# Conditioned transformer with six local-attention layers and an fp4-quantized feed-forward

A Trainium2 kernel in raw Bass, and a series of changes to it. Each change is traced through the code, then its result is given.

The kernel keeps 2048 tokens (8 sequences of 256) feature-major in SBUF and runs a first attention block, six layers of windowed attention with a gated feed-forward, a second attention block and a feed-forward on fp4-rounded values. Five engine programs run side by side: the sync engine loads weights, TensorE forms all products in the eight PSUM banks, ScalarE evaluates activations, VectorE and Pool do the elementwise work. Inside an attention phase, `steps` issues each compute engine's stages as a software pipeline over 8 head pairs and 8 sequences, and counting semaphores order producers and consumers. Between phases, `barrier` makes every engine drain and wait until all five have arrived. In the local layers the query and key projections are formed as three F32R products of a high and a low part of weights and tokens.

## The inputs

The reference program's inputs, by name, type and shape:

~~~text
L0_attn_x: float32 [8, 256, 128]
L0_attn_Wq: float32 [16, 64, 128]
L0_attn_Wk: float32 [16, 64, 128]
L0_attn_Wv: float32 [16, 64, 128]
L0_attn_Wo: float32 [128, 1024]
L0_attn_bo: float32 [128]
L0_ffn_Wqkv: float32 [6, 128, 3072]
L0_ffn_q_scale: float32 [6, 64]
L0_ffn_k_scale: float32 [6, 64]
L0_ffn_Wo: float32 [6, 1024, 128]
L0_ffn_ln_g: float32 [6, 128]
L0_ffn_ln_b: float32 [6, 128]
L0_ffn_W1: float32 [6, 128, 682]
L0_ffn_b1: float32 [6, 682]
L0_ffn_W2: float32 [6, 341, 128]
L0_ffn_b2: float32 [6, 128]
L0_c: float32 [8, 128]
L0_wmod: float32 [128, 768]
L1_attn_Wq: float32 [128, 1024]
L1_attn_Wk: float32 [128, 1024]
L1_attn_Wv: float32 [128, 1024]
L1_attn_Wo: float32 [1024, 128]
L1_ffn_w_gate: float32 [352, 128]
L1_ffn_w_up: float32 [352, 128]
L1_ffn_w_down: float32 [128, 352]
L1_c: float32 [8, 128]
L1_wmod: float32 [128, 768]
~~~

## The kernel

This version passes the check below. Parts that the changes do not touch are left out, as marked.

~~~python
from contextlib import ExitStack
import numpy as np
import concourse.bass as bass
from concourse import mybir
ALU = mybir.AluOpType
ACT = mybir.ActivationFunctionType
AX = mybir.AxisListType
F32 = mybir.dt.float32
F32R = mybir.dt.float32r
BF16 = mybir.dt.bfloat16
P = 128
B, S = 8, 256
T = B * S
DH = 64
PAIRS = 8
INNER = PAIRS * P
DEPTH = 6
WIN = 32
FI = 341
FCH = [(0, 128), (128, 128), (256, FI - 256)]
QI = 352
QCH = [(0, 128), (128, 128), (256, QI - 256)]
CH = 512
NCH = T // CH
SC0 = float(np.float32(1.0) / np.float32(0.04))
LN_EPS = 1e-5
NSCALE, NFLOOR, NBIAS = float(2.0 ** 24), float(2.0 ** -62), float(12 * np.log(2.0))
MASKED = -1.0e30
BIG = float(np.finfo(np.float32).max)
FIRST = 8
C_G, C_B, C_B2, C_B1A, C_B1G, C_QS, C_QSR, C_KS, C_KSR, NV = 0, 1, 2, 3, 6, 9, 10, 11, 12, 13
class Chain:
    def __init__(self, e, sem, base):
        self.e, self.sem, self.base, self.n = e, sem, base, 0
    def __call__(self, instruction):
        self.n += 1
        instruction.then_inc(self.sem, 1)
        self.e.wait_ge(self.sem, self.base + self.n)
def build(nc, xT, cT, wmod, bo, w0, w1, wl, f1, f2, cols, tabs, mask, mats, wgu, wd, out):
    ctx = ExitStack()
    with ctx:
        def sb(name, shape, dt=F32):
            return ctx.enter_context(nc.sbuf_tensor(name, shape, dt))
        def sem(name):
            return ctx.enter_context(nc.semaphore(name))
        X = sb("X", [P, T])
        R = sb("R", [P, T])
        H = sb("H", [P, T])
        WB = sb("WB", [P, 4 * INNER])
        WS = sb("WS", [P, 4 * INNER])
        WH = sb("WH", [P, 4 * INNER], F32R)
        WL = sb("WL", [P, 4 * INNER], F32R)
        WA = sb("WA", [P, 2 * INNER])
        W1 = sb("W1", [P, 2 * FI])
        W2 = sb("W2", [P, 3, P])
        CO = sb("CO", [P, DEPTH * NV])
        TAB = sb("TAB", [P, 4, S])
        LT = sb("LT", [P, 4, S])
        MSK = sb("MSK", [P, 256])
        MSKB = sb("MSKB", [P, 256], BF16)
        MAT = sb("MAT", [P, 3, P])
        IDB = sb("IDB", [P, P], BF16)
        CT = sb("CT", [P, 2, B])
        CE = sb("CE", [P, 2, B])
        CR = sb("CR", [P, 2, B])
        WM = sb("WM", [P, 2, 6 * P])
        MOD = sb("MOD", [P, 2, 6, B])
        MT = sb("MT", [P, 2, 2, 2, B])
        BO = sb("BO", [P, 2])
        KC = sb("KC", [P, 4])
        xs = sb("xs", [P, S])
        xh = sb("xh", [P, S], F32R)
        xl = sb("xl", [P, S], F32R)
        xc = sb("xc", [P, T])
        xq = sb("xq", [P, T])
        t1, t2, sq = (v.rearrange("p (a n) -> p a n", a=2)
                      for v in (xc[:, 0:1024], xc[:, 1024:2048], xq[:, 0:1024]))
        rl = sb("rl", [P, 2, 260])
        rn = sb("rn", [P, 2, 260])
        k1 = sb("k1", [P, 2, S])
        qz = sb("qz", [P, 2, 2, S])
        kT = sb("kT", [P, 2, WIN + S])
# ... lines 83 to 85 left out
        LIM = sb("LIM", [P, 16])
# ... lines 87 to 94 left out
        SH = sb("SH", [P, 6 * 1024])
        def share(at, *shape):
            names = "abcd"[:len(shape)]
            return SH[:, at:at + int(np.prod(shape))].rearrange(
                f"p ({' '.join(names)}) -> p {' '.join(names)}", **dict(zip(names, shape)))
# ... lines 100 to 107 left out
        WG = sb("WG", [P, 3, 2, P])
        WD = sb("WD", [P, QI])
        NQ = 6 * P
# ... lines 111 to 113 left out
        FX = WA
# ... lines 115 to 119 left out
        WGT = share(8 * S, 2, QI)
        WDT = share(8 * S + 2 * QI, 3, P)
        PS = ctx.enter_context(nc.psum_tensor("PS", [P, 8, 512], F32))
        s_in = sem("s_in")
        s_wb = sem("s_wb")
        s_ws = sem("s_ws")
        s_split = sem("s_split")
        s_hi = sem("s_hi")
        s_wa = sem("s_wa")
        s_wf = sem("s_wf")
        s_wq = sem("s_wq")
        s_out = sem("s_out")
        s_pass = sem("s_pass")
        s_bar = sem("s_bar")
        s_v = sem("s_v")
# ... lines 135 to 213 left out
        COUNTERS = [f_ge, f_gu, f_hg, f_res, f_y, g_av, g_d, g_exp, g_mx,
# ... lines 215 to 221 left out
        ONES, MEAN, IDN = MAT[:, 0, :], MAT[:, 1, :], MAT[:, 2, :]
        def wait_apart(e, sem, value):
            e.wait_ge(sem, value)
            e.sem_inc(s_pass, 1)
        def barrier(e, k):
            e.drain().then_inc(s_bar, 1)
            wait_apart(e, s_bar, (k + 1) * 5)
        LAYER0 = 4
        AFTER = LAYER0 + 3 * DEPTH
        def ln_dve(e, call, src, dst, shift, affine):
            c0 = call * NCH
            if shift:
                for c in range(NCH):
                    for hb in range(2):
                        a = c * CH + hb * S
                        e.tensor_copy(xq[0:DH, a:a + S], src[0:DH, a:a + S])
                        e.memset(xq[DH:P, a:a + 1], 0.0)
                        i = e.tensor_copy(xq[DH:P, a + 1:a + S], src[DH:P, a:a + S - 1])
                    i.then_inc(n_x, 1)
            for c in range(NCH):
                a = c * CH
                e.wait_ge(n_mu, FIRST + c0 + (c + 1))
                e.tensor_tensor(xc[:, a:a + CH], (xq if shift else src)[:, a:a + CH], PS[:, c, :],
                                ALU.subtract).then_inc(n_xc, 1)
            for c in range(NCH):
                a = c * CH
                e.wait_ge(n_rs, FIRST + c0 + (c + 1))
                e.tensor_tensor(xc[:, a:a + CH], xc[:, a:a + CH], xq[:, a:a + CH],
                                ALU.mult).then_inc(n_xn, 1)
                e.wait_ge(n_xn, FIRST + c0 + (c + 1))
                for hb in range(2):
                    g, o = affine(2 * c + hb)
                    e.tensor_scalar(dst[:, a + hb * S:a + hb * S + S], xc[:, a + hb * S:a + hb * S + S],
                                    g, o, ALU.mult, ALU.add)
        def ln_pe(e, call, src, shift, shifts):
            c0 = call * NCH
            for c in range(NCH):
                a = c * CH
                if shift:
                    e.wait_ge(n_x, FIRST + shifts * NCH + (c + 1))
                e.matmul(PS[:, c, :], MEAN, (xq if shift else src)[:, a:a + CH],
                         start=True, stop=True).then_inc(n_mu, 1)
            for c in range(NCH):
                e.wait_ge(n_sq, FIRST + c0 + (c + 1))
                e.matmul(PS[:, 4 + c, :], MEAN, xq[:, c * CH:(c + 1) * CH],
                         start=True, stop=True).then_inc(n_var, 1)
        def ln_act(e, call):
            c0 = call * NCH
            for c in range(NCH):
                a = c * CH
                e.wait_ge(n_xc, FIRST + c0 + (c + 1))
                e.activation(xq[:, a:a + CH], xc[:, a:a + CH], ACT.Square).then_inc(n_sq, 1)
            for c in range(NCH):
                a = c * CH
                e.wait_ge(n_var, FIRST + c0 + (c + 1))
                e.activation(xq[:, a:a + CH], PS[:, 4 + c, :], ACT.Ln, bias=KC[:, 2:3]).then_inc(n_ln, 1)
                e.wait_ge(n_ln, FIRST + c0 + (c + 1))
                e.activation(xq[:, a:a + CH], xq[:, a:a + CH], ACT.Exp, scale=-0.5).then_inc(n_rs, 1)
        NS = PAIRS
        def steps(e, base, stages, NS=PAIRS, B=B):
            last = max(lag for _, lag in stages)
            for s in range(NS):
                for stage, lag in stages:
                    if s >= lag:
                        stage(s - lag, base + (s - lag), 0)
            with e.Fori(1, B) as b:
                for s in range(NS):
                    for stage, lag in stages:
                        stage((s - lag) % NS, base + b * NS + (s - lag), b - 1 if s < lag else b)
            for s in range(NS, NS + last):
                for stage, lag in stages:
                    if s - lag < NS:
                        stage(s - lag, base + ((B - 1) * NS + s - lag), B - 1)
        HPV = INNER
        def local_pe(e, l):
            wait_apart(e, s_wa, (l + 1) * 16)
            wait_apart(e, s_split, l + 1)
            def exact(out, w):
                e.matmul(out, WH[:, w:w + P], xh[:, :], start=True, stop=False)
                e.matmul(out, WL[:, w:w + P], xh[:, :], start=False, stop=False)
                return e.matmul(out, WH[:, w:w + P], xl[:, :], start=False, stop=True)
            def project(t, n, b):
                p = t % 2
                if t == 0:
                    e.wait_ge(s_xs, FIRST + (l * B + b + 1) * 4)
                e.wait_ge(s_t1, FIRST + n - 1)
                w = t * 512
                exact(PS[:, p, 0:S], w)
                exact(PS[:, p, S:2 * S], w + P).then_inc(s_qk, 1)
            def project_more(t, n, b):
                w = t * 512
                e.wait_ge(s_t2, FIRST + n)
                exact(PS[:, 2, 0:S], w + 2 * P)
                exact(PS[:, 2, S:2 * S], w + 3 * P).then_inc(s_rot, 1)
                e.wait_ge(s_vev, FIRST + n)
                for j in range(2):
                    i = e.matmul(PS[:, 5, j * P:(j + 1) * P], xs[:, j * P:(j + 1) * P],
                                 WA[:, t * P:(t + 1) * P],
                                 start=True, stop=True)
                i.then_inc(s_vp, 1)
            def norms(t, n, b):
                p = t % 2
                e.wait_ge(s_sq, FIRST + n + 1)
                e.wait_ge(s_ln, FIRST + n)
                e.matmul(PS[:, 3, 0:S], ONES, sq[:, p, S:2 * S], start=True, stop=True)
                for j in range(2):
                    i = e.matmul(PS[:, 3, S + 2 * j:S + 2 * j + 2], sq[:, p, j * P:(j + 1) * P],
                                 MAT[:, 0, 0:P:DH], start=True, stop=True)
                i.then_inc(s_ssq, 1)
# ... lines 331 to 346 left out
            def values(t, n, b):
                p = t % 2
                e.wait_ge(s_pt, FIRST + n + 1)
                e.wait_ge(s_oev, FIRST + n)
                for h in range(2):
                    o = PS[h * DH:(h + 1) * DH, 6, :]
                    e.matmul(o[:, 0:S], vb[:, t, 0, h * DH:(h + 1) * DH], pt[:, p, 0, h, :],
                             start=True, stop=False, skip_group_check=True)
                    i = e.matmul(o[:, P:S], vb[:, t, 1, h * DH:(h + 1) * DH],
                                 pt[:, p, 1, h, 0:P], start=False, stop=True, skip_group_check=True)
                i.then_inc(s_av, 1)
            def project_out(t, n, b):
                p = t % 2
                e.wait_ge(s_oev, FIRST + n + 1)
                if t == 0:
                    e.wait_ge(s_res, FIRST + l * B + b)
                i = e.matmul(PS[:, 7, 0:S], WA[:, HPV + t * P:HPV + (t + 1) * P], ot[:, p, :],
                             start=(t == 0), stop=(t == NS - 1))
                i.then_inc(s_wo, 1)
            steps(e, l * (B * NS), [(values, 6), (project, 0), (project_more, 0), (scores, 2),
                                    (norms, 0), (project_out, 7)])
        def local_act(e, l):
            def squares(t, n, b):
                p = t % 2
                e.wait_ge(s_qk, FIRST + n + 1)
                e.wait_ge(s_ssq, FIRST + n - 1)
                e.activation(sq[:, p, :], PS[:, p, :], ACT.Square).then_inc(s_sq, 1)
            def evac_v(t, n, b):
                e.wait_ge(s_vp, FIRST + n + 1)
                e.wait_ge(s_av, FIRST + n - 7)
                e.activation(vb[:, t, :, :], PS[:, 5, 0:2 * P].rearrange("p (j d) -> p j d", j=2),
                             ACT.Copy).then_inc(s_vev, 1)
            def norms(t, n, b):
                p = t % 2
                e.wait_ge(s_ssq, FIRST + n + 1)
                e.wait_ge(s_rn, FIRST + n)
                e.activation(rl[:, p, :], PS[:, 3, 0:260], ACT.Ln, bias=KC[:, 0:1],
                             scale=NSCALE).then_inc(s_ln, 1)
                e.wait_ge(s_ln, FIRST + n + 1)
                e.wait_ge(s_kn, FIRST + n - 1)
                e.activation(rn[:, p, :], rl[:, p, :], ACT.Exp, bias=KC[:, 1:2],
                             scale=-0.5).then_inc(s_rn, 1)
# ... lines 389 to 398 left out
            def evac(t, n, b):
                p = t % 2
                e.wait_ge(s_av, FIRST + n + 1)
                e.wait_ge(s_wo, FIRST + n - 1)
                e.activation(ot[:, p, :], PS[:, 6, 0:S], ACT.Copy).then_inc(s_oev, 1)
            steps(e, l * (B * NS), [(evac, 7), (norms, 1), (exps, 3), (squares, 0), (evac_v, 0)])
        def local_dve(e, l, lv, lt_base):
            for i, col in enumerate((C_QS, C_KS, C_QSR, C_KSR)):
                k = e.tensor_scalar(LT[:, i, :], TAB[:, i, :], CO[:, bass.ds(lv + col, 1)], None, ALU.mult)
            k.then_inc(s_v, 1)
            wait_apart(e, s_v, lt_base + l + 1)
            def tokens(t, n, b):
                if t == 0:
                    e.wait_ge(s_vp, FIRST + n)
                    e.tensor_copy(xs[0:DH, :], R[0:DH, bass.ds(b * S, S)]).then_inc(s_xs, 1)
                    e.tensor_copy(xs[DH:P, 1:S], R[DH:P, bass.ds(b * S, S - 1)]).then_inc(s_xs, 1)
                    e.wait_ge(s_xs, FIRST + (l * B + b) * 4 + 2)
                    e.tensor_copy(xh[:, :], xs[:, :]).then_inc(s_xs, 1)
                    e.wait_ge(s_xs, FIRST + (l * B + b) * 4 + 3)
                    e.tensor_tensor(xl[:, :], xs[:, :], xh[:, :], ALU.subtract).then_inc(s_xs, 1)
            def rotary(t, n, b):
                p = t % 2
                e.wait_ge(s_sq, FIRST + n + 1)
                e.wait_ge(s_add, FIRST + n - 1)
                e.tensor_tensor(t1[:, p, :], PS[:, p, :], LT[:, 0:2, :].rearrange("p a n -> p (a n)"),
                                ALU.mult).then_inc(s_t1, 1)
            def rotary_more(t, n, b):
                p = t % 2
                e.wait_ge(s_rot, FIRST + n + 1)
                e.tensor_tensor(t2[:, p, :], PS[:, 2, :], LT[:, 2:4, :].rearrange("p a n -> p (a n)"),
                                ALU.mult).then_inc(s_t2, 1)
            def keys(t, n, b):
                p = t % 2
                e.wait_ge(s_rn, FIRST + n + 1)
                e.wait_ge(s_exp, FIRST + n - 3)
                e.tensor_scalar(rq[:, t % 4, :], rn[:, p, S:S + 4], 1e12, None, ALU.min)
                e.wait_ge(s_add, FIRST + n + 1)
                e.wait_ge(s_sc, FIRST + n - 1)
                e.scalar_tensor_tensor(out=kT[:, p, WIN:], in0=rn[:, p, 0:S], scalar=1e12,
                                       in1=k1[:, p, :], op0=ALU.min, op1=ALU.mult).then_inc(s_kn, 1)
            def maxima(t, n, b):
                p = t % 2
                e.wait_ge(s_sc, FIRST + n + 1)
                e.tensor_reduce(mx[:, p, 0:4], PS[:, 4, 0:256].rearrange("p (g k) -> p g k", g=4),
                                AX.X, ALU.max).then_inc(s_mx, 1)
                e.wait_ge(s_mx, FIRST + n + 1)
                e.wait_ge(s_exp, FIRST + n - 1)
                e.scalar_tensor_tensor(out=nb[:, p, :], in0=mx[:, p, 0:4], scalar=-1.0,
                                       in1=rq[:, t % 4, :], op0=ALU.mult, op1=ALU.mult).then_inc(s_nb, 1)
            def sums(t, n, b):
                p = t % 2
                e.wait_ge(s_exp, FIRST + n + 1)
                e.wait_ge(s_pn, FIRST + n - 1)
                e.reciprocal(rs[:, p, 0:4], sm[:, p, 0:4]).then_inc(s_rs, 1)
            def turn(t, n, b):
                p = t % 2
                e.wait_ge(s_pn, FIRST + n + 1)
# ... lines 456 to 462 left out
                e.transpose(pt[P - WIN:P, p, 0, :, P:P + WIN],
                            v[0:WIN, 1, :, 0, :]).then_inc(s_pt, 1)
            def residual(t, n, b):
                if t == NS - 1:
                    e.wait_ge(s_wo, FIRST + n + 1)
                    e.tensor_tensor(R[:, bass.ds(b * S, S)], PS[:, 7, 0:S], R[:, bass.ds(b * S, S)],
                                    ALU.add).then_inc(s_res, 1)
            steps(e, l * (B * NS), [(tokens, 0), (sums, 4), (maxima, 3), (turn, 5), (rotary, 0),
                                    (rotary_more, 0), (keys, 1), (residual, 7)])
        def local_pool(e, l):
            def add(t, n, b):
                p = t % 2
                e.wait_ge(s_t1, FIRST + n + 1)
                e.wait_ge(s_t2, FIRST + n + 1)
                e.wait_ge(s_kn, FIRST + n - 1)
                e.wait_ge(s_sc, FIRST + n - 1)
                e.tensor_tensor(k1[:, p, :], t1[:, p, S:], t2[:, p, S:], ALU.add).then_inc(s_pl, 1)
                for h in range(2):
                    r = slice(h * DH, (h + 1) * DH)
                    i = e.tensor_tensor(qz[r, p, h, :], t1[r, p, 0:S], t2[r, p, 0:S], ALU.add)
                    if h == 0:
                        i.then_inc(s_pl, 1)
                        e.wait_ge(s_pl, FIRST + 2 * n + 2)
                i.then_inc(s_add, 1)
                e.wait_ge(s_add, FIRST + n + 1)
            def divide(t, n, b):
                p = t % 2
                e.wait_ge(s_rs, FIRST + n + 1)
                e.wait_ge(s_pt, FIRST + n - 1)
                e.tensor_tensor(pn[:, p, 0:256].rearrange("p (g k) -> p g k", g=4),
                                pe_[:, p, 0:256].rearrange("p (g k) -> p g k", g=4),
                                rs[:, p, 0:4].rearrange("p (g o) -> p g o", o=1)
                                .broadcast_to([P, 4, 64]), ALU.mult).then_inc(s_pn, 1)
            steps(e, l * (B * NS), [(add, 1), (divide, 4)])
        def block_pe(e, k):
            e.wait_ge(s_wb, (k + 1) * 16)
            def project(t, n, b):
                if t == 0:
                    e.wait_ge(g_xs, FIRST + k * B + b + 1)
                e.wait_ge(g_qev, FIRST + n)
                e.matmul(PS[:, 0, 0:S], WB[:, t * P:(t + 1) * P], xs[:, :], start=True, stop=True)
                e.matmul(PS[:, 0, S:2 * S], WB[:, INNER + t * P:INNER + (t + 1) * P], xs[:, :],
                         start=True, stop=True).then_inc(g_qk, 1)
                e.wait_ge(g_vev, FIRST + n)
                for j in range(2):
                    i = e.matmul(PS[:, 1, j * P:(j + 1) * P], xs[:, j * P:(j + 1) * P],
                                 WB[:, 2 * INNER + t * P:2 * INNER + (t + 1) * P],
                                 start=True, stop=True)
                i.then_inc(g_vp, 1)
            def scores(t, n, b):
                p = t % 2
                e.wait_ge(g_qev, FIRST + n + 1)
                e.wait_ge(g_d, FIRST + n)
                for j in range(2):
                    for h in range(2):
                        i = e.matmul(PS[:, 2 + j, h * S:(h + 1) * S], qz[:, p, h, j * P:(j + 1) * P],
                                     kT[:, p, WIN:], start=True, stop=True)
                i.then_inc(g_sc, 1)
            def turn(t, n, b):
                p = t % 2
                e.wait_ge(g_pn, FIRST + n + 1)
# ... lines 524 to 543 left out
            def project_out(t, n, b):
                p = t % 2
                e.wait_ge(g_oev, FIRST + n + 1)
                if t == 0:
                    e.wait_ge(g_res, FIRST + k * B + b)
                i = e.matmul(PS[:, 7, 0:S], WB[:, 3 * INNER + t * P:3 * INNER + (t + 1) * P],
                             ot[:, p, :], start=(t == 0), stop=(t == NS - 1))
                i.then_inc(g_wo, 1)
# ... lines 552 to 581 left out
            def evac_pt(t, n, b):
                p = t % 2
                e.wait_ge(g_tp, FIRST + n + 1)
                e.wait_ge(g_av, FIRST + n - 1)
                e.activation(pt[:, p, 0, :, :].rearrange("p a n -> p (a n)"), PS[:, 4, :],
                             ACT.Copy).then_inc(g_pta, 1)
                if k:
                    e.activation(pt[:, p, 1, :, :].rearrange("p a n -> p (a n)"), PS[:, 5, :],
                                 ACT.Copy).then_inc(g_ptv, 1)
            def evac_o(t, n, b):
                p = t % 2
                e.wait_ge(g_av, FIRST + n + 1)
                e.wait_ge(g_wo, FIRST + n - 1)
                e.activation(ot[:, p, :], PS[:, 6, 0:S], ACT.Copy).then_inc(g_oev, 1)
            def tokens(t, n, b):
                if t == 0:
                    e.wait_ge(g_vp, FIRST + n)
                    e.activation(xs[:, :], H[:, bass.ds(b * S, S)], ACT.Copy).then_inc(g_xs, 1)
            steps(e, k * (B * NS), [(tokens, 0), (evac_o, 8), (evac_pt, 6), (exps, 3), (evac_qkv, 0)])
        def block_dve(e, k):
            SOFT, WGHT = (2, 2), (0, 2)
# ... lines 603 to 648 left out
            def evac_pt(t, n, b):
                p = t % 2
                e.wait_ge(g_tp, FIRST + n + 1)
                e.wait_ge(g_av, FIRST + n - 1)
                e.tensor_copy(pt[:, p, 1, :, :].rearrange("p a n -> p (a n)"),
                              PS[:, 5, :]).then_inc(g_ptv, 1)
            def residual(t, n, b):
                if t == NS - 1:
                    e.wait_ge(g_wo, FIRST + n + 1)
                    Chain(e, s_cr, k * B + b)(
                        e.tensor_scalar(yr[:, :], PS[:, 7, 0:S], BO[:, k:k + 1],
                                        MOD[:, k, 2, bass.ds(b, 1)], ALU.add, ALU.mult))
                    e.tensor_tensor(X[:, bass.ds(b * S, S)], X[:, bass.ds(b * S, S)], yr[:, :],
                                    ALU.add).then_inc(g_res, 1)
            steps(e, k * (B * NS), [(weights, 4), (soft, 2)] + [(evac_pt, 6)] * (k == 0) + [(residual, 8)])
        def block_pool(e, k):
            def divide(t, n, b):
# ... lines 666 to 671 left out
                else:
# ... lines 673 to 679 left out
                    j.then_inc(g_f, 1)
                    e.wait_ge(g_f, FIRST + n - k * B * NS + 1)
                    v = [a[:, p, :].rearrange("p (g q) -> p g q", g=16) for a in (pn, pe_)]
                    f = wt[:, p, :].rearrange("p (g o) -> p g o", o=1).broadcast_to([P, 16, 64])
                e.tensor_tensor(v[0], v[1], f, ALU.mult).then_inc(g_pn, 1)
            steps(e, k * (B * NS), [(divide, 4)])
        def ffn_pe(e, l):
            e.wait_ge(s_wf, (l + 1) * 48)
            def hidden(c):
                for i, (o, w) in enumerate(FCH):
                    if c:
                        e.wait_ge(f_gu, FIRST + l * 12 + (c - 1) * 3 + i + 1)
                    x = H[:, c * CH:(c + 1) * CH]
                    e.matmul(PS[0:w, 2 * i, :], W1[:, o:o + w], x, start=True, stop=True)
                    e.matmul(PS[0:w, 2 * i + 1, :], W1[:, FI + o:FI + o + w], x,
                             start=True, stop=True).then_inc(f_hg, 1)
            def down(c):
                e.wait_ge(f_gu, FIRST + l * 12 + 3 * (c + 1))
                if c >= 2:
                    e.wait_ge(f_res, FIRST + l * 4 + c - 1)
                for i, (o, w) in enumerate(FCH):
                    j = e.matmul(PS[:, 6 + c % 2, :], W2[0:w, i, :], hg[0:w, c % 2, i, :],
                                 start=(i == 0), stop=(i == 2))
                j.then_inc(f_y, 1)
# ... lines 704 to 708 left out
        def ffn_act(e, l, lv):
            for c in range(NCH):
                for i, (o, w) in enumerate(FCH):
                    if c:
                        e.wait_ge(f_gu, FIRST + l * 12 + (c - 1) * 3 + i + 1)
                    wait_apart(e, f_hg, FIRST + l * 12 + 3 * c + i + 1)
                    e.activation(ga[0:w, i, :], PS[0:w, 2 * i + 1, :], ACT.Gelu,
                                 bias=CO[0:w, bass.ds(lv + C_B1G + i, 1)]).then_inc(f_ge, 1)
        def ffn_dve(e, l, lv):
            def residual(c):
                e.wait_ge(f_y, FIRST + l * 4 + c + 1)
                r = R[:, c * CH:(c + 1) * CH]
                e.scalar_tensor_tensor(out=r, in0=PS[:, 6 + c % 2, :], scalar=CO[:, bass.ds(lv + C_B2, 1)],
                                       in1=r, op0=ALU.add, op1=ALU.add).then_inc(f_res, 1)
            for c in range(NCH):
                for i, (o, w) in enumerate(FCH):
                    e.wait_ge(f_ge, FIRST + l * 12 + 3 * c + i + 1)
                    if c >= 2 and i == 0:
                        e.wait_ge(f_y, FIRST + l * 4 + c - 1)
                    e.scalar_tensor_tensor(out=hg[0:w, c % 2, i, :], in0=PS[0:w, 2 * i, :],
                                           scalar=CO[0:w, bass.ds(lv + C_B1A + i, 1)], in1=ga[0:w, i, :],
                                           op0=ALU.add, op1=ALU.mult).then_inc(f_gu, 1)
                if c:
                    residual(c - 1)
            residual(NCH - 1)
        HID = 6
        QC = 11
        WIDTH = [6 * P, QI] + [CH] * NCH
        def job_act(e, n, p, x, w):
            e.wait_ge(q_q, FIRST + n - 1)
            e.activation(fa[p][:, 0:w], x, ACT.Abs)
            e.activation(fn[p][:, 0:w], x, ACT.Sign).then_inc(q_abs, 1)
        def job_pool(e, n, p, w):
            e.wait_ge(q_sc, FIRST + n + 1)
            e.tensor_tensor(fn[p][:, 0:w].rearrange("p (b q) -> p b q", q=16),
                            fn[p][:, 0:w].rearrange("p (b q) -> p b q", q=16),
                            fs2[:, p, 0:w // 16].rearrange("p (b o) -> p b o", o=1)
                            .broadcast_to([P, w // 16, 16]), ALU.mult).then_inc(q_sp, 1)
        def job_dve(e, n, p, w):
            chain = Chain(e, s_v, W_CHAIN0 + n * QC)
            a, c, t = fa[p][:, 0:w], fc[:, 0:w], ft[:, 0:w]
            sc, rc = fs[:, 0:w // 16], fr[:, 0:w // 16]
            blocks = a.rearrange("p (b q) -> p b q", q=16)
            e.wait_ge(q_abs, FIRST + n + 1)
            chain(e.tensor_reduce(sc, blocks, AX.X, ALU.max))
            chain(e.tensor_scalar(sc, sc, 1.0 / 6.0, 1e-12, ALU.mult, ALU.max))
            e.tensor_scalar(fs2[:, p, 0:w // 16], sc, 0.5, None, ALU.mult).then_inc(q_sc, 1)
            chain(e.reciprocal(rc, sc))
            chain(e.tensor_tensor(blocks, blocks, rc.rearrange("p (b o) -> p b o", o=1)
                                  .broadcast_to([P, w // 16, 16]), ALU.mult))
            e.tensor_scalar(c, a, 0.25, None, ALU.is_gt)
            chain(e.tensor_scalar(t, a, 5.0, 2.0, ALU.is_gt, ALU.mult))
            for m, v in ((0.75, c), (2.5, t), (1.25, c), (3.5, t), (1.75, c)):
                chain(e.scalar_tensor_tensor(out=v, in0=a, scalar=m, in1=v, op0=ALU.is_gt, op1=ALU.add))
            chain(e.scalar_tensor_tensor(out=c, in0=t, scalar=2.0, in1=c, op0=ALU.mult, op1=ALU.add))
            e.wait_ge(q_sp, FIRST + n + 1)
            e.wait_ge(q_t, FIRST + n - 1)
            e.tensor_tensor(fq[p][:, 0:w], c, fn[p][:, 0:w], ALU.mult).then_inc(q_q, 1)
            chain.n += 1
            e.wait_ge(q_q, FIRST + n + 1)
            assert chain.n == QC + 1
        def fp4_pe(e):
            for c in range(NCH):
                for j in range(4):
                    o = c * CH + j * P
                    i = e.transpose(PS[:, c, j * P:(j + 1) * P], H[:, o:o + P], IDN)
                i.then_inc(q_x, 1)
            e.wait_ge(q_q, FIRST + 1)
            for k in range(2):
                for i, (o, w) in enumerate(QCH):
                    j = e.transpose(PS[:, 4 + k, o:o + w], fq[0][0:w, (2 * i + k) * P:(2 * i + k + 1) * P],
                                    MAT[0:w, 2, 0:w])
            j.then_inc(q_t, 1)
            e.wait_ge(q_q, FIRST + 2)
            for i, (o, w) in enumerate(QCH):
                j = e.transpose(PS[0:w, 6, i * P:(i + 1) * P], fq[1][:, o:o + w], IDN)
            j.then_inc(q_t, 1)
            for c in range(NCH):
                e.wait_ge(q_q, FIRST + 3 + c)
                e.wait_ge(q_ev, FIRST + c + 1)
                for j in range(4):
                    i = e.transpose(PS[:, 7 - c % 2, j * P:(j + 1) * P], fq[c % 2][:, j * P:(j + 1) * P], IDN)
                i.then_inc(q_t, 1)
            def hidden(t, n, b):
                e.wait_ge(q_tok, FIRST + n - HID + 1)
                e.wait_ge(q_mul, FIRST + n - HID)
                for k in range(2):
                    for j in range(2):
                        i = e.matmul(PS[:, 2 + 2 * k + j, 0:QI], hT[:, t, j * P:(j + 1) * P], WGT[:, k, :],
                                     start=True, stop=True)
                i.then_inc(q_gu, 1)
            def turn(t, n, b):
                e.wait_ge(q_q, FIRST + n + 1)
                e.wait_ge(q_ev, FIRST + n)
                for i, (o, w) in enumerate(QCH):
                    for j in range(2):
                        x = e.transpose(PS[0:w, i // 2, (2 * (i % 2) + j) * P:(2 * (i % 2) + j + 1) * P],
                                        fq[t][:, j * QI + o:j * QI + o + w], IDN)
                x.then_inc(q_t, 1)
            def down(t, n, b):
                e.wait_ge(q_ev, FIRST + n + 1)
                e.wait_ge(q_res, FIRST + n - HID)
                for i, (o, w) in enumerate(QCH):
                    x = e.matmul(PS[:, 7, 0:S], WDT[0:w, i, :], h3[0:w, t, i, :],
                                 start=(i == 0), stop=(i == 2))
                x.then_inc(q_y, 1)
            steps(e, HID, [(hidden, 0), (turn, 2), (down, 2)], 2, B // 2)
        def fp4_act(e):
            def take(n):
                e.wait_ge(q_t, FIRST + n + 1)
                if n == 0:
                    i = e.activation(WGT[:, :, :], PS[:, 4:6, 0:QI], ACT.Copy)
                elif n == 1:
                    for j, (o, w) in enumerate(QCH):
                        i = e.activation(WDT[0:w, j, :], PS[0:w, 6, j * P:(j + 1) * P], ACT.Copy)
                else:
                    i = e.activation(H[:, (n - 2) * CH:(n - 1) * CH], PS[:, 7 - n % 2, :], ACT.Copy)
                i.then_inc(q_ev, 1)
            for n in range(HID + 2):
                if n < HID:
                    if n >= 2:
                        e.wait_ge(q_x, FIRST + n - 1)
                    x = (WG[:, :, :, :].rearrange("p i k n -> p (i k n)"), WD[:, :])[n] if n < 2 \
                        else PS[:, n - 2, :]
                    job_act(e, n, n % 2, x, WIDTH[n])
                if n >= 2:
                    take(n - 2)
            e.wait_ge(q_ev, FIRST + HID)
            def tokens(t, n, b):
                e.wait_ge(q_gu, FIRST + n - HID - 1)
                e.activation(hT[:, t, :], H[:, bass.ds(b * 2 * S + t * S, S)], ACT.Copy).then_inc(q_tok, 1)
            def silu(t, n, b):
                e.wait_ge(q_gu, FIRST + n - HID + 1)
                e.wait_ge(q_mul, FIRST + n - HID)
                e.activation(fg[:, :].rearrange("p (j n) -> p j n", j=2), PS[:, 2:4, 0:QI],
                             ACT.Silu).then_inc(q_silu, 1)
            def magnitudes(t, n, b):
                e.wait_ge(q_mul, FIRST + n - HID + 1)
                job_act(e, n, t, fx[t][:, 0:2 * QI], 2 * QI)
            def take_hidden(t, n, b):
                e.wait_ge(q_t, FIRST + n + 1)
                e.wait_ge(q_y, FIRST + n - HID - 1)
                e.activation(h3[:, t, 0:2, :].rearrange("p i n -> p (i n)"), PS[:, 0, :], ACT.Copy)
                w = QCH[2][1]
                e.activation(h3[0:w, t, 2, :], PS[0:w, 1, 0:S], ACT.Copy).then_inc(q_ev, 1)
            steps(e, HID, [(tokens, 0), (silu, 0), (magnitudes, 0), (take_hidden, 2)], 2, B // 2)
        def fp4_pool(e):
            for n in range(HID):
                job_pool(e, n, n % 2, WIDTH[n])
            def scales(t, n, b):
                job_pool(e, n, t, 2 * QI)
            steps(e, HID, [(scales, 0)], 2, B // 2)
        def fp4_dve(e):
            for n in range(HID):
                job_dve(e, n, n % 2, WIDTH[n])
            def product(t, n, b):
                e.wait_ge(q_silu, FIRST + n - HID + 1)
                e.wait_ge(q_abs, FIRST + n - 1)
                e.tensor_tensor(fx[t][:, 0:2 * QI].rearrange("p (j n) -> p j n", j=2), PS[:, 4:6, 0:QI],
                                fg[:, :].rearrange("p (j n) -> p j n", j=2), ALU.mult).then_inc(q_mul, 1)
            def quantize(t, n, b):
                job_dve(e, n, t, 2 * QI)
            def residual(t, n, b):
                e.wait_ge(q_y, FIRST + n - HID + 1)
                x = X[:, bass.ds(b * 2 * S + t * S, S)]
                e.scalar_tensor_tensor(out=x, in0=PS[:, 7, 0:S], scalar=MOD[:, 1, 5, bass.ds(b * 2 + t, 1)],
                                       in1=x, op0=ALU.mult, op1=ALU.add).then_inc(q_res, 1)
            steps(e, HID, [(product, 0), (quantize, 1), (residual, 2)], 2, B // 2)
        M_CHAIN = 8
# ... lines 878 to 881 left out
        def _(e):
# ... lines 883 to 885 left out
            for k in range(2):
                e.dma_start(CT[:, k, :], cT[k]).then_inc(s_in, 16)
                e.dma_start(WM[:, k, :], wmod[k]).then_inc(s_in, 16)
            e.dma_start(BO[:, 0:1], bo).then_inc(s_in, 16)
            e.dma_start(CO[:, :], cols).then_inc(s_in, 16)
            e.dma_start(TAB[:, :, :], tabs).then_inc(s_in, 16)
            e.dma_start(MSK[:, :], mask).then_inc(s_in, 16)
            e.dma_start(MAT[:, :, :], mats).then_inc(s_in, 16)
            e.dma_start(WB[:, :], w0).then_inc(s_wb, 16)
            e.dma_start(WS[:, :], wl[0, :, 0:4 * INNER]).then_inc(s_ws, 16)
            e.dma_start(WA[:, :], wl[0, :, 4 * INNER:]).then_inc(s_wa, 16)
            for i, (o, w) in enumerate(QCH):
                e.dma_start(WG[0:w, i, :, :], wgu[o:o + w, :, :]).then_inc(s_wq, 16)
            e.dma_start(WD[:, :], wd).then_inc(s_wq, 16)
            def ffn_weights(l):
                e.dma_start(W1[:, :], f1[bass.ds(l, 1)].rearrange("l p n -> (l p) n")).then_inc(s_wf, 16)
                e.dma_start(W2[:, 0:2, :], f2[bass.ds(l, 1), 0:256, :]
                            .rearrange("l (i p) n -> (l p) i n", p=P)).then_inc(s_wf, 16)
                e.dma_start(W2[0:FI - 256, 2, :], f2[bass.ds(l, 1), 256:FI, :]
                            .rearrange("l p n -> (l p) n")).then_inc(s_wf, 16)
            for k in range(LAYER0):
                barrier(e, k)
                if k == 2:
                    e.dma_start(WB[:, :], w1).then_inc(s_wb, 16)
            with e.Fori(0, DEPTH - 1) as l:
                ffn_weights(l)
                wait_apart(e, s_split, l + 1)
                e.dma_start(WS[:, :], wl[bass.ds(l + 1, 1), :, 0:4 * INNER]
                            .rearrange("l p n -> (l p) n")).then_inc(s_ws, 16)
                barrier(e, l * 3 + LAYER0)
                e.dma_start(WA[:, :], wl[bass.ds(l + 1, 1), :, 4 * INNER:]
                            .rearrange("l p n -> (l p) n")).then_inc(s_wa, 16)
                barrier(e, l * 3 + LAYER0 + 1)
                barrier(e, l * 3 + LAYER0 + 2)
            ffn_weights(DEPTH - 1)
            for k in range(3):
                barrier(e, AFTER - 3 + k)
            for k in range(4):
                barrier(e, AFTER + k)
            e.wait_ge(q_res, FIRST + B)
            e.dma_start(out, X[:, :]).then_inc(s_out, 16)
            e.wait_ge(s_out, 16)
        @block.tensor
        def _(e):
# ... lines 930 to 989 left out
        def _(e):
            def split(l):
                wait_apart(e, s_ws, (l + 1) * 16)
                e.tensor_copy(WH[:, :], WS[:, :]).then_inc(s_hi, 1)
                e.wait_ge(s_hi, l + 1)
                e.tensor_tensor(WL[:, :], WS[:, :], WH[:, :], ALU.subtract).then_inc(s_split, 1)
            chain = Chain(e, s_pz, 0)
            for r in (slice(0, DH), slice(DH, P)):
# ... lines 998 to 1004 left out
            barrier(e, 1)
            split(0)
            block_pool(e, 0)
            barrier(e, 2)
            chain(e.memset(pt[:, :, :, :, :].rearrange("p a b c n -> p (a b c n)"), 0.0))
            chain(e.memset(xs[DH:P, 0:1], 0.0))
            barrier(e, 3)
            with e.Fori(0, DEPTH - 1) as l:
                local_pool(e, l)
                barrier(e, l * 3 + LAYER0)
                split(l + 1)
                barrier(e, l * 3 + LAYER0 + 1)
                barrier(e, l * 3 + LAYER0 + 2)
            local_pool(e, DEPTH - 1)
            for k in range(3):
                barrier(e, AFTER - 3 + k)
            barrier(e, AFTER)
            barrier(e, AFTER + 1)
# ... lines 1023 to 1027 left out
        def _(e):
            def mod(k, scale, offset):
                return lambda b: (MOD[:, k, scale, b:b + 1], MOD[:, k, offset, b:b + 1])
# ... lines 1031 to 1039 left out
            chain(e.reciprocal(CR[:, :, :], CE[:, :, :]))
            e.tensor_tensor(CE[:, :, :], CT[:, :, :], CR[:, :, :], ALU.mult).then_inc(s_m, 1)
            e.wait_ge(s_m, 2)
            chain(e.tensor_copy(MOD[:, :, :, :].rearrange("p k j b -> p k (j b)"), PS[:, 0:2, 0:6 * B]))
# ... lines 1044 to 1056 left out
            ln_dve(e, 0, X, H, False, mod(0, 1, 0))
            barrier(e, 1)
            block_dve(e, 0)
            barrier(e, 2)
            ln_dve(e, 1, X, R, False, mod(0, 4, 3))
            barrier(e, 3)
            with e.Fori(0, DEPTH) as l:
                lv = l * NV
                local_dve(e, l, lv, L_CHAIN0)
                barrier(e, l * 3 + LAYER0)
                ln_dve(e, l + 2, R, H, True,
                       lambda b: (CO[:, bass.ds(lv + C_G, 1)], CO[:, bass.ds(lv + C_B, 1)]))
                barrier(e, l * 3 + LAYER0 + 1)
# ... lines 1070 to 1083 left out
def _tables():
# ... lines 1085 to 1095 left out
    return np.stack([np.tile(t.T, (2, 1)) for t in tabs], 1).astype(np.float32)
def _mask():
    i, j = np.arange(WIN)[:, None], np.arange(2 * WIN)[None, :]
    band = np.where((j < i) | (j > i + WIN), MASKED, 0.0)
    m = np.zeros((4, WIN, 2, 2, 2 * WIN), np.float32)
    m[:] = band[None, :, None, None, :]
    m[0, :, 0, :, :WIN] = MASKED
    return m.reshape(P, 256)
def _mats():
    ones = np.kron(np.eye(2), np.ones((DH, DH)))
    return np.stack([ones, np.full((P, P), 1.0 / P), np.eye(P)], 1).astype(np.float32)
def kernel(**inputs):
# ... lines 1108 to 1110 left out
    def chunks(w):
        return w.reshape(-1, P, w.shape[-1]).transpose(1, 0, 2).reshape(P, -1)
# ... lines 1113 to 1137 left out
    args = [nc.dram_tensor(k, v.shape, mybir.dt.from_np(v.dtype), kind="ExternalInput").ap()
            for k, v in arrays.items()]
    o = nc.dram_tensor("out_x", (P, T), F32, kind="ExternalOutput").ap()
# ... lines 1141 to 1145 left out
~~~

## The check

Each version is built for the chip and then run in the instruction-level simulator with its race detector on. The run must end, and the outputs must be finite and agree with the reference within bounds. A version can fail by a data race (a PSUM bank conflict among them), a semaphore race, a deadlock, NaN or inf, wrong values, a read of memory that it has not written, or a refusal by the build. The simulator fills memory that was never written with NaN and refuses most reads of bytes that still belong to an earlier tile.

## Change 1, to the kernel above

~~~diff
--- before.py
+++ after.py
@@ -47,6 +47,8 @@
         R = sb("R", [P, T])
         H = sb("H", [P, T])
         WB = sb("WB", [P, 4 * INNER])
+        XH = sb("XH", [P, T], F32R)
+        XL = sb("XL", [P, T], F32R)
         WS = sb("WS", [P, 4 * INNER])
         WH = sb("WH", [P, 4 * INNER], F32R)
         WL = sb("WL", [P, 4 * INNER], F32R)
@@ -63,16 +65,14 @@
         CT = sb("CT", [P, 2, B])
         CE = sb("CE", [P, 2, B])
         CR = sb("CR", [P, 2, B])
-        WM = sb("WM", [P, 2, 6 * P])
         MOD = sb("MOD", [P, 2, 6, B])
         MT = sb("MT", [P, 2, 2, 2, B])
         BO = sb("BO", [P, 2])
         KC = sb("KC", [P, 4])
         xs = sb("xs", [P, S])
-        xh = sb("xh", [P, S], F32R)
-        xl = sb("xl", [P, S], F32R)
         xc = sb("xc", [P, T])
         xq = sb("xq", [P, T])
+        WM = xq[:, 0:12 * P].rearrange("p (k n) -> p k n", k=2)
         t1, t2, sq = (v.rearrange("p (a n) -> p a n", a=2)
                       for v in (xc[:, 0:1024], xc[:, 1024:2048], xq[:, 0:1024]))
         rl = sb("rl", [P, 2, 260])
@@ -125,6 +125,8 @@
         s_ws = sem("s_ws")
         s_split = sem("s_split")
         s_hi = sem("s_hi")
+        s_xh = sem("s_xh")
+        s_xl = sem("s_xl")
         s_wa = sem("s_wa")
         s_wf = sem("s_wf")
         s_wq = sem("s_wq")
@@ -296,23 +298,25 @@
         def local_pe(e, l):
             wait_apart(e, s_wa, (l + 1) * 16)
             wait_apart(e, s_split, l + 1)
-            def exact(out, w):
-                e.matmul(out, WH[:, w:w + P], xh[:, :], start=True, stop=False)
-                e.matmul(out, WL[:, w:w + P], xh[:, :], start=False, stop=False)
-                return e.matmul(out, WH[:, w:w + P], xl[:, :], start=False, stop=True)
+            wait_apart(e, s_xl, (l + 1) * 2 * NCH)
+            def exact(out, w, b):
+                xh, xl = (x[:, bass.ds(b * S, S)] for x in (XH, XL))
+                e.matmul(out, WH[:, w:w + P], xh, start=True, stop=False)
+                e.matmul(out, WL[:, w:w + P], xh, start=False, stop=False)
+                return e.matmul(out, WH[:, w:w + P], xl, start=False, stop=True)
             def project(t, n, b):
                 p = t % 2
-                if t == 0:
-                    e.wait_ge(s_xs, FIRST + (l * B + b + 1) * 4)
                 e.wait_ge(s_t1, FIRST + n - 1)
                 w = t * 512
-                exact(PS[:, p, 0:S], w)
-                exact(PS[:, p, S:2 * S], w + P).then_inc(s_qk, 1)
+                exact(PS[:, p, 0:S], w, b)
+                exact(PS[:, p, S:2 * S], w + P, b).then_inc(s_qk, 1)
             def project_more(t, n, b):
                 w = t * 512
                 e.wait_ge(s_t2, FIRST + n)
-                exact(PS[:, 2, 0:S], w + 2 * P)
-                exact(PS[:, 2, S:2 * S], w + 3 * P).then_inc(s_rot, 1)
+                exact(PS[:, 2, 0:S], w + 2 * P, b)
+                exact(PS[:, 2, S:2 * S], w + 3 * P, b).then_inc(s_rot, 1)
+                if t == 0:
+                    e.wait_ge(s_xs, FIRST + (l * B + b + 1) * 2)
                 e.wait_ge(s_vev, FIRST + n)
                 for j in range(2):
                     i = e.matmul(PS[:, 5, j * P:(j + 1) * P], xs[:, j * P:(j + 1) * P],
@@ -402,6 +406,17 @@
                 e.wait_ge(s_wo, FIRST + n - 1)
                 e.activation(ot[:, p, :], PS[:, 6, 0:S], ACT.Copy).then_inc(s_oev, 1)
             steps(e, l * (B * NS), [(evac, 7), (norms, 1), (exps, 3), (squares, 0), (evac_v, 0)])
+        def split_tokens(e, l, c):
+            a = c * CH
+            def shifted(x, o):
+                return x[DH:P, a:a + CH].rearrange("p (b n) -> p b n", n=S)[:, :, o:o + S - 1]
+            e.tensor_copy(XH[0:DH, a:a + CH], R[0:DH, a:a + CH]).then_inc(s_xh, 1)
+            e.tensor_copy(shifted(XH, 1), shifted(R, 0)).then_inc(s_xh, 1)
+            wait_apart(e, s_xh, (l * NCH + c + 1) * 2)
+            e.tensor_tensor(XL[0:DH, a:a + CH], R[0:DH, a:a + CH], XH[0:DH, a:a + CH],
+                            ALU.subtract).then_inc(s_xl, 1)
+            e.tensor_tensor(shifted(XL, 1), shifted(R, 0), shifted(XH, 1),
+                            ALU.subtract).then_inc(s_xl, 1)
         def local_dve(e, l, lv, lt_base):
             for i, col in enumerate((C_QS, C_KS, C_QSR, C_KSR)):
                 k = e.tensor_scalar(LT[:, i, :], TAB[:, i, :], CO[:, bass.ds(lv + col, 1)], None, ALU.mult)
@@ -412,10 +427,6 @@
                     e.wait_ge(s_vp, FIRST + n)
                     e.tensor_copy(xs[0:DH, :], R[0:DH, bass.ds(b * S, S)]).then_inc(s_xs, 1)
                     e.tensor_copy(xs[DH:P, 1:S], R[DH:P, bass.ds(b * S, S - 1)]).then_inc(s_xs, 1)
-                    e.wait_ge(s_xs, FIRST + (l * B + b) * 4 + 2)
-                    e.tensor_copy(xh[:, :], xs[:, :]).then_inc(s_xs, 1)
-                    e.wait_ge(s_xs, FIRST + (l * B + b) * 4 + 3)
-                    e.tensor_tensor(xl[:, :], xs[:, :], xh[:, :], ALU.subtract).then_inc(s_xs, 1)
             def rotary(t, n, b):
                 p = t % 2
                 e.wait_ge(s_sq, FIRST + n + 1)
@@ -720,6 +731,8 @@
                 r = R[:, c * CH:(c + 1) * CH]
                 e.scalar_tensor_tensor(out=r, in0=PS[:, 6 + c % 2, :], scalar=CO[:, bass.ds(lv + C_B2, 1)],
                                        in1=r, op0=ALU.add, op1=ALU.add).then_inc(f_res, 1)
+                e.wait_ge(f_res, FIRST + l * 4 + c + 1)
+                split_tokens(e, l + 1, c)
             for c in range(NCH):
                 for i, (o, w) in enumerate(FCH):
                     e.wait_ge(f_ge, FIRST + l * 12 + 3 * c + i + 1)
@@ -1008,12 +1021,14 @@
             barrier(e, 2)
             chain(e.memset(pt[:, :, :, :, :].rearrange("p a b c n -> p (a b c n)"), 0.0))
             chain(e.memset(xs[DH:P, 0:1], 0.0))
+            for x in (XH[:, :].bitcast(F32), XL[:, :].bitcast(F32)):
+                chain(e.memset(x[DH:P, 0:T:S], 0.0))
             barrier(e, 3)
             with e.Fori(0, DEPTH - 1) as l:
                 local_pool(e, l)
                 barrier(e, l * 3 + LAYER0)
+                barrier(e, l * 3 + LAYER0 + 1)
                 split(l + 1)
-                barrier(e, l * 3 + LAYER0 + 1)
                 barrier(e, l * 3 + LAYER0 + 2)
             local_pool(e, DEPTH - 1)
             for k in range(3):
@@ -1060,6 +1075,8 @@
             barrier(e, 2)
             ln_dve(e, 1, X, R, False, mod(0, 4, 3))
             barrier(e, 3)
+            for c in range(NCH):
+                split_tokens(e, 0, c)
             with e.Fori(0, DEPTH) as l:
                 lv = l * NV
                 local_dve(e, l, lv, L_CHAIN0)
~~~

The change splits tokens into whole-sequence XH and XL in `split_tokens`, run before the layers and after each `residual`, places WM inside xq, and moves `split(l + 1)` behind a later barrier. Two things are to be checked: whether every read of WM finishes before xq is first overwritten, and whether XH and XL are complete for layer l before `exact` reads them and stay unchanged until it finishes.

`WM` is now columns 0 to 1535 of `xq`, filled by the start-up loads. Its products land in PSUM, and VectorE copies `PS[:, 0:2, 0:6 * B]` into `MOD` behind `e.wait_ge(s_m, 2)`. `ln_dve(e, 0, X, H, False, mod(0, 1, 0))` stands after that copy and, without the shift, writes no `xq`. The first writer is the Square in `ln_act`, which waits on `n_xc` from that call's subtraction. The products are therefore read out before `xq` changes.

`split_tokens` adds 2 to `s_xl` per chunk, 8 per layer, and `local_pe` waits for `(l + 1) * 2 * NCH`: 8 for layer 0, 48 for layer 5. Each subtraction follows the wait on `s_xh`, so XH is complete as well. Pool clears column 0 of each sequence's upper half before barrier 3, and the first split follows that barrier.

The split for layer l + 1 sits in `residual` of `ffn_dve`, behind `f_res` and past `barrier(e, l * 3 + LAYER0)`, where all five engines have drained after layer l's attention. No `exact` of layer l is still reading.

Verdict: it passes the check.

Result: the version passed the check.

## Change 2, on top of change 1

~~~diff
--- before.py
+++ after.py
@@ -1021,7 +1021,7 @@
             barrier(e, 2)
             chain(e.memset(pt[:, :, :, :, :].rearrange("p a b c n -> p (a b c n)"), 0.0))
             chain(e.memset(xs[DH:P, 0:1], 0.0))
-            for x in (XH[:, :].bitcast(F32), XL[:, :].bitcast(F32)):
+            for x in (WB[:, 0:T], WB[:, T:2 * T]):
                 chain(e.memset(x[DH:P, 0:T:S], 0.0))
             barrier(e, 3)
             with e.Fori(0, DEPTH - 1) as l:
~~~

The change points two strided memsets on the Pool engine at two halves of WB, where they previously cleared columns of XH and XL. Two things are to be checked: whether the memsets of WB are ordered against the load of w1 and leave its weights intact, and whether the first column of each sequence in XH[DH:P] and XL[DH:P] is written before `exact` reads it.

After `barrier(e, 2)` the sync engine issues `e.dma_start(WB[:, :], w1).then_inc(s_wb, 16)`, which raises `s_wb` from 16 to 32. After the same barrier Pool clears `pt` and column 0 of the upper half of `xs`, then writes zeros to partitions 64 to 127 of columns 0, 256, ..., 1792 of WB and of the same columns 2048 further on. Pool's only waits here are those of its own chain on `s_pz`; none is on `s_wb`. What barrier 2 brings covers the w0 load, at 16, and not the load of w1 issued behind it.

The first of the two memsets is thus a write to WB unordered against the DMA's write of the same bytes. If a zero lands last, a w1 weight is lost, so this is harmful on a chip as well. The data race arises here, before barrier 3.

XH and XL hold a second fault. `shifted(XH, 1)` and `shifted(XL, 1)` fill columns 1 to 255 of each sequence, and nothing now writes column 0 of the upper half, which `exact` reads. That read lies beyond barrier 3, so the memset is met first.

Verdict: it fails with a data race.

Result: the version failed with a data race.

~~~text
RaceCondition: Single-core race (core 0)
WRITE(WB) without proper synchronization with prior op WRITE(WB) that updates s_wb to 32, but this WRITE only waited on s_wb >= 16. The prior op is SDMA packets on HWDGE queue of SP (qSPDynamicHW) engines 0,1,2,3,4,5,6,7,8,9,10,11,12,13,14,15 (#17 on engine 0).
Prior Instruction I-148 :  SP DMACopy out=[dt.float32@WB_set:[[4096, 128], [1, 4096]]] in=[dt.float32@in_w1_set:[[4096, 128], [1, 4096]]] queue=qSPDynamicHW mode=Copy oob_is_err=True cce_op=AluOpType.bypass single_packet=False ant_dge_precooked=True  update:S[s_wb]+=16
Current Instruction I-4398 :  PL Memset wait:S[s_pz]>=9 out=[dt.float32@WB_set+262144:[[4096, 64], [256, 8]]] mode=Const constant=0  update:S[s_pz]++1
~~~

## Change 3, to the kernel above

~~~diff
--- before.py
+++ after.py
@@ -905,8 +905,6 @@
                             .rearrange("l p n -> (l p) n")).then_inc(s_wf, 16)
             for k in range(LAYER0):
                 barrier(e, k)
-                if k == 2:
-                    e.dma_start(WB[:, :], w1).then_inc(s_wb, 16)
             with e.Fori(0, DEPTH - 1) as l:
                 ffn_weights(l)
                 wait_apart(e, s_split, l + 1)
@@ -920,6 +918,7 @@
             ffn_weights(DEPTH - 1)
             for k in range(3):
                 barrier(e, AFTER - 3 + k)
+            e.dma_start(WB[:, :], w1).then_inc(s_wb, 16)
             for k in range(4):
                 barrier(e, AFTER + k)
             e.wait_ge(q_res, FIRST + B)
~~~

The change moves the load of w1 into WB from the barrier loop before the layers to a point after the last layer's barriers. Two things are to be checked: whether the wait on s_wb in `block_pe(e, 1)` can pass only after the moved load has landed, and whether every earlier access to WB has finished when that load is issued.

Two loads raise `s_wb`, 16 each: w0 before the barriers and the moved w1. `block_pe` waits for `(k + 1) * 16`, so block 0 needs 16 and block 1 needs 32. With w0 worth only 16, the value 32 requires the full increment of the moved load. The sync engine issues that load right after barrier AFTER - 1 with no further wait, so nothing TensorE does while it waits for 32 can hold the load back, and no circle forms.

WB is read by the products of block 0. Its last `project_out` has n = 63, and VectorE's `residual` waits for `g_wo` at FIRST + 64 before it adds the last sequence. Matmuls complete in program order, as the Trainium skill (TensorE: Matmul & The Clock Gate) states, so every earlier read of WB in that block is finished by then.

VectorE enters `barrier(e, 2)` only after `block_dve(e, 0)`, and the sync engine reaches the moved load nineteen barriers later. The six layers use WH, WL, WA, W1 and W2 for their products, not WB. The load finds WB idle.

Verdict: it passes the check.

Result: the version passed the check.

## Change 4, to the kernel above

~~~diff
--- before.py
+++ after.py
@@ -350,10 +350,13 @@
                 e.wait_ge(s_oev, FIRST + n)
                 for h in range(2):
                     o = PS[h * DH:(h + 1) * DH, 6, :]
-                    e.matmul(o[:, 0:S], vb[:, t, 0, h * DH:(h + 1) * DH], pt[:, p, 0, h, :],
+                    v, a = vb[:, t, :, h * DH:(h + 1) * DH], pt[:, p, :, h, :]
+                    e.matmul(o[:, 0:P + WIN], v[:, 0, :], a[:, 0, 0:P + WIN],
                              start=True, stop=False, skip_group_check=True)
-                    i = e.matmul(o[:, P:S], vb[:, t, 1, h * DH:(h + 1) * DH],
-                                 pt[:, p, 1, h, 0:P], start=False, stop=True, skip_group_check=True)
+                    e.matmul(o[:, P + WIN:S], v[:, 1, :], a[:, 1, WIN:P],
+                             start=True, stop=True, skip_group_check=True)
+                    i = e.matmul(o[:, P:P + WIN], v[:, 1, :], a[:, 1, 0:WIN],
+                                 start=False, stop=True, skip_group_check=True)
                 i.then_inc(s_av, 1)
             def project_out(t, n, b):
                 p = t % 2
@@ -467,7 +470,7 @@
                     e.wait_ge(s_wo, FIRST + n + 1)
                     e.tensor_tensor(R[:, bass.ds(b * S, S)], PS[:, 7, 0:S], R[:, bass.ds(b * S, S)],
                                     ALU.add).then_inc(s_res, 1)
-            steps(e, l * (B * NS), [(tokens, 0), (sums, 4), (maxima, 3), (turn, 5), (rotary, 0),
+            steps(e, l * (B * NS), [(sums, 4), (maxima, 3), (tokens, 0), (turn, 5), (rotary, 0),
                                     (rotary_more, 0), (keys, 1), (residual, 7)])
         def local_pool(e, l):
             def add(t, n, b):
@@ -1012,8 +1015,8 @@
             with e.Fori(0, DEPTH - 1) as l:
                 local_pool(e, l)
                 barrier(e, l * 3 + LAYER0)
+                barrier(e, l * 3 + LAYER0 + 1)
                 split(l + 1)
-                barrier(e, l * 3 + LAYER0 + 1)
                 barrier(e, l * 3 + LAYER0 + 2)
             local_pool(e, DEPTH - 1)
             for k in range(3):
~~~

The change splits the products in `values` into three matmuls per head, reorders `tokens` in the DVE stage list, and moves `split(l + 1)` one barrier later. Two things are to be checked: whether columns P:P + WIN of PS bank 6 hold the sum of both contributions after the last matmul, and whether every pt column left out of the products holds zero.

For head h, all three products go to bank 6, partitions h * DH to h * DH + 63, which are two whole quadrants. The first writes columns 0 to 159 with `start=True`. The second writes columns 160 to 255, also with `start=True`. The third writes `o[:, P:P + WIN]`, columns 128 to 159, with `start=False` and is meant to add.

A matmul that starts a group clears the written-bits of the whole 2 KiB bank over the quadrants it touches, not just of its own columns (the Trainium skill, PSUM — Partial Sum Buffer). The second product therefore clears the bits that the first had set on columns 128 to 159. The third finds them clear and overwrites. Those 32 queries keep the keys of block 1 and lose the share of keys 96 to 127.

For the columns left out, `_mask` gives each group of 32 queries at most its own 32 keys and the 32 before. Keys 0 to 127 reach no query past 159, and `pt` is zeroed before the layers. That omission is harmless, but `evac` copies the broken sums into `ot`, and the outputs are wrong.

Verdict: it gives wrong values.

Result: the version gave wrong values.

~~~text
output 0 (8, 256, 128): relative error 4.399e-02 (under 2e-2 is asked for); farthest at (1, 131, 20): 6.018439769744873 for -3.942932605743408
~~~

## Change 5, on top of change 1

~~~diff
--- before.py
+++ after.py
@@ -32,10 +32,10 @@
 class Chain:
     def __init__(self, e, sem, base):
         self.e, self.sem, self.base, self.n = e, sem, base, 0
-    def __call__(self, instruction):
+    def __call__(self, instruction, behind=0):
         self.n += 1
         instruction.then_inc(self.sem, 1)
-        self.e.wait_ge(self.sem, self.base + self.n)
+        self.e.wait_ge(self.sem, self.base + self.n - behind)
 def build(nc, xT, cT, wmod, bo, w0, w1, wl, f1, f2, cols, tabs, mask, mats, wgu, wd, out):
     ctx = ExitStack()
     with ctx:
@@ -745,8 +745,10 @@
                     residual(c - 1)
             residual(NCH - 1)
         HID = 6
-        QC = 11
+        QC = 12
         WIDTH = [6 * P, QI] + [CH] * NCH
+        def but_first(stage):
+            return lambda t, n, b: None if isinstance(n, int) and n == HID else stage(t, n, b)
         def job_act(e, n, p, x, w):
             e.wait_ge(q_q, FIRST + n - 1)
             e.activation(fa[p][:, 0:w], x, ACT.Abs)
@@ -769,10 +771,11 @@
             chain(e.reciprocal(rc, sc))
             chain(e.tensor_tensor(blocks, blocks, rc.rearrange("p (b o) -> p b o", o=1)
                                   .broadcast_to([P, w // 16, 16]), ALU.mult))
-            e.tensor_scalar(c, a, 0.25, None, ALU.is_gt)
-            chain(e.tensor_scalar(t, a, 5.0, 2.0, ALU.is_gt, ALU.mult))
+            chain(e.tensor_scalar(c, a, 0.25, None, ALU.is_gt), 1)
+            chain(e.tensor_scalar(t, a, 5.0, 2.0, ALU.is_gt, ALU.mult), 1)
             for m, v in ((0.75, c), (2.5, t), (1.25, c), (3.5, t), (1.75, c)):
-                chain(e.scalar_tensor_tensor(out=v, in0=a, scalar=m, in1=v, op0=ALU.is_gt, op1=ALU.add))
+                chain(e.scalar_tensor_tensor(out=v, in0=a, scalar=m, in1=v, op0=ALU.is_gt, op1=ALU.add),
+                      0 if m == 1.75 else 1)
             chain(e.scalar_tensor_tensor(out=c, in0=t, scalar=2.0, in1=c, op0=ALU.mult, op1=ALU.add))
             e.wait_ge(q_sp, FIRST + n + 1)
             e.wait_ge(q_t, FIRST + n - 1)
@@ -796,7 +799,7 @@
             for i, (o, w) in enumerate(QCH):
                 j = e.transpose(PS[0:w, 6, i * P:(i + 1) * P], fq[1][:, o:o + w], IDN)
             j.then_inc(q_t, 1)
-            for c in range(NCH):
+            def tokens(c):
                 e.wait_ge(q_q, FIRST + 3 + c)
                 e.wait_ge(q_ev, FIRST + c + 1)
                 for j in range(4):
@@ -825,7 +828,12 @@
                     x = e.matmul(PS[:, 7, 0:S], WDT[0:w, i, :], h3[0:w, t, i, :],
                                  start=(i == 0), stop=(i == 2))
                 x.then_inc(q_y, 1)
-            steps(e, HID, [(hidden, 0), (turn, 2), (down, 2)], 2, B // 2)
+            for c in range(NCH - 1):
+                tokens(c)
+            e.wait_ge(q_abs, FIRST + HID)
+            hidden(0, HID, 0)
+            tokens(NCH - 1)
+            steps(e, HID, [(but_first(hidden), 0), (turn, 2), (down, 2)], 2, B // 2)
         def fp4_act(e):
             def take(n):
                 e.wait_ge(q_t, FIRST + n + 1)
@@ -837,16 +845,6 @@
                 else:
                     i = e.activation(H[:, (n - 2) * CH:(n - 1) * CH], PS[:, 7 - n % 2, :], ACT.Copy)
                 i.then_inc(q_ev, 1)
-            for n in range(HID + 2):
-                if n < HID:
-                    if n >= 2:
-                        e.wait_ge(q_x, FIRST + n - 1)
-                    x = (WG[:, :, :, :].rearrange("p i k n -> p (i k n)"), WD[:, :])[n] if n < 2 \
-                        else PS[:, n - 2, :]
-                    job_act(e, n, n % 2, x, WIDTH[n])
-                if n >= 2:
-                    take(n - 2)
-            e.wait_ge(q_ev, FIRST + HID)
             def tokens(t, n, b):
                 e.wait_ge(q_gu, FIRST + n - HID - 1)
                 e.activation(hT[:, t, :], H[:, bass.ds(b * 2 * S + t * S, S)], ACT.Copy).then_inc(q_tok, 1)
@@ -864,7 +862,21 @@
                 e.activation(h3[:, t, 0:2, :].rearrange("p i n -> p (i n)"), PS[:, 0, :], ACT.Copy)
                 w = QCH[2][1]
                 e.activation(h3[0:w, t, 2, :], PS[0:w, 1, 0:S], ACT.Copy).then_inc(q_ev, 1)
-            steps(e, HID, [(tokens, 0), (silu, 0), (magnitudes, 0), (take_hidden, 2)], 2, B // 2)
+            for n in range(HID + 2):
+                if n < HID:
+                    if n >= 2:
+                        e.wait_ge(q_x, FIRST + n - 1)
+                    x = (WG[:, :, :, :].rearrange("p i k n -> p (i k n)"), WD[:, :])[n] if n < 2 \
+                        else PS[:, n - 2, :]
+                    job_act(e, n, n % 2, x, WIDTH[n])
+                if n >= 2:
+                    take(n - 2)
+                if n == HID:
+                    e.wait_ge(q_ev, FIRST + 3)
+                    tokens(0, HID, 0)
+                    silu(0, HID, 0)
+            e.wait_ge(q_ev, FIRST + HID)
+            steps(e, HID, [(but_first(tokens), 0), (but_first(silu), 0), (magnitudes, 0), (take_hidden, 2)], 2, B // 2)
         def fp4_pool(e):
             for n in range(HID):
                 job_pool(e, n, n % 2, WIDTH[n])
~~~

The change lets several `job_dve` instructions wait one chain step behind, and issues the first `hidden`, `tokens` and `silu` of the fp4 phase ahead of the last token transposes. Two things are to be checked: whether each relaxed wait still covers the last write of c or t that the next instruction reads, and whether the early `hidden` finds PS banks 2 to 5 free and its operands ready.

Steps 5 to 11 of a job's chain write c, t, c, t, c, t, c. Steps 5 to 10 wait one behind, so the wait after step k is for k - 1. Step 7 reads the c of step 5 after a wait for 5; step 8 reads the t of step 6 after a wait for 6; the same holds through step 11. VectorE's queue is strict FIFO, so a count of k - 1 means that the first k - 1 are done. Step 11 has m = 1.75 and waits in full, so step 12 finds both c and t. Twelve increments match `QC = 12`.

The early `hidden` writes banks 2 to 5. Banks 2 and 3 were last read by `job_act` 4 and 5, and `e.wait_ge(q_abs, FIRST + HID)` counts all six. Banks 4 and 5 were read by `take(0)`, which also fills WGT; `tokens(0)` waits for its `q_ev`. `hT` comes behind `q_tok`: ScalarE copies it after `take(2)` has written H's first 512 columns.

ScalarE reaches that copy after `take(4)`, which needs `q_t` at FIRST + 5, given by `tokens(2)` ahead of `hidden`. No circle forms. `but_first` drops only the integer n = HID in `steps`.

Verdict: it passes the check.

Result: the version passed the check.

## Change 6, on top of change 1

~~~diff
--- before.py
+++ after.py
@@ -1021,8 +1021,6 @@
             barrier(e, 2)
             chain(e.memset(pt[:, :, :, :, :].rearrange("p a b c n -> p (a b c n)"), 0.0))
             chain(e.memset(xs[DH:P, 0:1], 0.0))
-            for x in (XH[:, :].bitcast(F32), XL[:, :].bitcast(F32)):
-                chain(e.memset(x[DH:P, 0:T:S], 0.0))
             barrier(e, 3)
             with e.Fori(0, DEPTH - 1) as l:
                 local_pool(e, l)
~~~

The change removes the Pool engine's two memsets that cleared the first column of each sequence in the upper half of XH and XL. Two things are to be checked: whether every column of XH[DH:P] and XL[DH:P] that `exact` reads has been written beforehand, and whether all waits on s_pz match the count that the shortened chain reaches.

`exact` reads `x[:, bass.ds(b * S, S)]` of XH and XL: 128 partitions, all 256 columns of sequence b. In the lower half, `split_tokens` writes full chunks, `XH[0:DH, a:a + CH]` and the same span of XL. In the upper half it writes through `shifted(XH, 1)` and `shifted(XL, 1)`, whose slice `o:o + S - 1` with o = 1 covers columns 1 to 255 of each sequence. Column 0 was written only by the two deleted memsets.

After the change, partitions 64 to 127 of columns 0, 256, ..., 1792 are never written. In the upper half the subtraction into XL reads XH only through `shifted(XH, 1)` and passes. The first matmul of `exact` in layer 0, with `WH` and the whole first sequence of XH, meets the unwritten column. XL has the same hole, but its product comes third.

The `s_pz` chain is not at fault: `Chain` adds 1 to `self.n` at each call and waits for `self.base + self.n`, so two fewer calls mean two fewer increments and no wait for a missing one. The read of unwritten XH ends the run.

Verdict: it reads memory that it has not written, or goes out of bounds.

Result: the version read memory that it had not written, or went out of bounds.

~~~text
RuntimeError: Attempt to read data for sbuf tensor XH (id: 10) accessed memory that's partially uninitialized
~~~
